# A change to a kernel

A Trainium2 kernel in raw Bass. Each change is traced through the code before it is run; then its result is given, and at the end why.

## The inputs

From the reference program:

~~~python
kernel_name = 'mk_gnn_preln_d4_gnn_r64_fdc7d8'
~~~

The reference program's inputs, by name, type and shape:

~~~text
x: float32 [50000, 128]
src: int32 [12500]
dst: int32 [12500]
L0_gnn_Ws_rel: float32 [4, 128, 128]
L0_gnn_bs_rel: float32 [4, 128]
L0_gnn_Ws_root: float32 [4, 128, 128]
L1_gnn_W1: float32 [128, 32]
L1_gnn_b1: float32 [32]
L1_gnn_W2: float32 [32, 32]
L1_gnn_b2: float32 [32]
L1_gnn_W3: float32 [32, 32]
L1_gnn_b3: float32 [32]
L1_gnn_Wlin: float32 [32, 128]
L1_gnn_blin: float32 [128]
L2_gnn_Wm1: float32 [256, 256]
L2_gnn_bm1: float32 [256]
L2_gnn_Wm2: float32 [256, 256]
L2_gnn_bm2: float32 [256]
L2_gnn_Wm3: float32 [256, 128]
L2_gnn_bm3: float32 [128]
L2_gnn_Wn1: float32 [256, 256]
L2_gnn_bn1: float32 [256]
L2_gnn_Wn2: float32 [256, 128]
L2_gnn_bn2: float32 [128]
~~~

## The kernel

This version passes the check below. Parts that the changes do not touch are left out, as marked.

~~~python
import numpy as np
import concourse.bass as bass
from concourse import mybir
from contextlib import ExitStack
F32 = mybir.dt.float32
I32 = mybir.dt.int32
U8 = mybir.dt.uint8
ALU = mybir.AluOpType
ACT = mybir.ActivationFunctionType
N = 50000
D = 128
E = 12500
HG = 32
LAYERS = 4
HOPS = 10
ALPHA = 0.1
EPS = 1e-5
P = 128
TPC = 4
CH = TPC * P
NCH = -(-E // CH)
NT = NCH * TPC
NE = NCH * CH
# ... lines 24 to 26 left out
class Events:
    def __init__(self, sem, names, chunks, lead=0):
        self.sem, self.names, self.chunks, self.lead = sem, names, chunks, lead
        self.size = len(names) * chunks
    def at(self, i, name, u, before=0):
        return i * self.size + ((self.lead - before) * self.size + self.names.index(name) * self.chunks + u + 1)
# ... lines 33 to 39 left out
    def sem(self, name):
        self.sems.append(self.nc.alloc_semaphore(name))
        return self.sems[-1]
# ... lines 43 to 45 left out
def load_weights(nc, a, sb, pb, sem):
# ... lines 47 to 50 left out
    root, rel = tile("root", [P, LAYERS, D]), tile("rel", [P, LAYERS, D])
    b_rel = tile("b_rel", [P, LAYERS])
    w1, wlin = tile("w1", [P, HG]), tile("wlin", [HG, D])
    w3t = tile("w3t", [HG, TPC, HG])
    bd2, wc = tile("bd2", [P, P]), tile("wc", [P, TPC, D])
    b3 = tile("b3", [HG, 1])
    b1row, b2row, bm3row = tile("b1row", [P, HG]), tile("b2row", [P, HG]), tile("bm3row", [P, D])
    wm1, wm2, wm3 = tile("wm1", [P, 2, 256]), tile("wm2", [P, 2, 256]), tile("wm3", [P, 2, D])
    wn1, wn2 = tile("wn1", [P, 2, 256]), tile("wn2", [P, 2, D])
# ... lines 60 to 65 left out
    power = tile("power", [P, CH // P * 2])
    with Phase(nc) as ctx:
        ps = ctx.enter_context(nc.psum_tensor("ps_setup", [P, 3, 512], F32))
# ... lines 69 to 91 left out
        for t in range(TPC):
            rows = slice(t * HG, (t + 1) * HG)
# ... lines 94 to 111 left out
        def _(pe):
            pe.wait_ge(loaded, 16 * (len(plain) + len(packed)))
            pe.wait_ge(summed, 1)
            pe.matmul(ps[:, 0, 0:D], w3t[:].rearrange("k t i -> k (t i)"), wlin[:], start=True, stop=True)
# ... lines 116 to 120 left out
        def _(dve):
# ... lines 122 to 126 left out
            dve.tensor_scalar(iso_b1[:], raw[:, 0:1], 0.5, None, ALU.mult)
            dve.tensor_scalar(iso_b2[:], raw[:, 1:2], 0.5, None, ALU.mult)
# ... lines 129 to 132 left out
            for t in range(TPC):
                g = slice(t * HG, (t + 1) * HG)
                ins = dve.tensor_copy(wc[g, t, :], ps[g, 0, 0:D])
            ins.then_inc(summed, 1)
            dve.wait_ge(summed, 2)
            dve.scalar_tensor_tensor(out=iso_b2[:], in0=ps[:, 1, 0:1], scalar=0.25, in1=iso_b2[:],
                                     op0=ALU.mult, op1=ALU.add)
            dve.tensor_tensor(bz[:], bz[:], raw[:, 2:3], ALU.add).then_inc(summed, 1)
            dve.wait_ge(summed, 3)
            dve.tensor_scalar(dst_bz[:], bz[:], 0.5, None, ALU.mult).then_inc(summed, 1)
            dve.wait_ge(folded, 2)
            dve.wait_ge(summed, 4)
            dve.scalar_tensor_tensor(out=iso_bz[:], in0=ps[:, 0, 0:1], scalar=0.25, in1=dst_bz[:],
                                     op0=ALU.mult, op1=ALU.add)
    return w
def isolated_rows(nc, a, w, name, chunks, passes, taps=None, slots=None):
    U = chunks
    whole = taps is None
    PE_ = (["t0"] + [f"l{l}" for l in range(LAYERS)] + ["tx1", "t1", "g1", "g2", "g3", "tx2", "t2", "na", "nb", "up"]
           + ["tx3"])
# ... lines 153 to 180 stand in the diff
        NTAP = 10
        if not whole:
            tap = [sb(f"tap{k}", [P, CH]) for k in range(2)]
            idx = [ctx.enter_context(nc.sbuf_tensor(f"{name}_idx{u}", [P, TPC], I32)) for u in range(U)]
            idx_in = sem("idx_in")
            tap_stored = [[sem(f"tap{k}_stored{u}") for u in range(U)] for k in range(2)]
        block = ctx.enter_context(nc.Block())
        last = passes - 1
        def wait(eng, ev, i, what, u):
            eng.wait_ge(ev.sem, ev.at(i, what, u))
        def loop(eng, body):
            if last:
                with eng.Fori(0, last) as i:
                    body(i)
            body(last)
        def row0(i, u):
            if isinstance(i, int) and whole:
                return min((i * U + u) * CH, N - CH)
            return i * (U * CH) + u * CH
        def dram(t, i, u):
            r0 = row0(i, u)
            rows = t[bass.ds(r0, CH), :] if not isinstance(r0, int) else t[r0:r0 + CH, :]
            return rows.rearrange("(p t) f -> p (t f)", t=TPC)
        @block.sync
        def _(sp):
            def body(i):
                if whole:
                    for u in range(U):
                        sp.wait_ge(x_used[u], i + 1)
                        sp.dma_start(xin[u][:], dram(a["x"], i, u)).then_inc(x_in[u], 16)
                    for u in range(U):
                        wait(sp, dve_ev, i, "o", u)
                        if not isinstance(i, int) or u < U - 1:
                            pass
                        else:
                            sp.wait_ge(stored[u - 1], 16 * (i + 2))
                        sp.dma_start(dram(a["out"], i, u), out[u][:]).then_inc(stored[u], 16)
# ... lines 218 to 224 stand in the diff
            for u in range(U):
                sp.sem_inc(stored[u], 16)
                if not whole:
                    for k in range(2):
                        sp.sem_inc(tap_stored[k][u], 16)
            loop(sp, body)
            for u in range(U):
                if whole:
                    sp.wait_ge(stored[u], 16 * passes + 16)
                else:
                    for k in range(2):
                        sp.wait_ge(tap_stored[k][u], 16 * passes * NTAP // 2 + 16)
        @block.gpsimd
        def _(pool):
            if not whole:
                def fetch(i):
                    for u in range(U):
# ... lines 242 to 245 left out
                        pool.sem_inc(held, 1)
                        for t in range(TPC):
                            pool.indirect_dma_start(
                                xin[u][:, t * D:(t + 1) * D], None, a["x"],
                                bass.IndirectOffsetOnAxis(idx[u][:, t:t + 1], 0),
                                bounds_check=bound, oob_is_err=False).then_inc(x_in[u], 16)
            bound = pool.to_reg(N - 1)
            def body(i):
                for k in range(4):
                    if k == 2 and not whole and i is not last:
                        fetch(i + 1)
                    for u in range(U):
                        wait(pool, dve_ev, i, f"ve{k}", u)
                        pool.tensor_tensor(rs[u][:], ve[u][:], w["power"][:, 0:TPC], ALU.pow).then_inc(pool_ev.sem, 1)
            if not whole:
                fetch(0)
            loop(pool, body)
        @block.tensor
        def _(pe):
# ... lines 265 to 271 stand in the diff
                done(ins)
            def back(src, u):
                for t in range(TPC):
                    c = slice(t * P, (t + 1) * P)
                    ins = pe.transpose(ps[u][:, c], src[:, c], w["ident"][:])
                done(ins)
            def body(i):
                us = range(U)
                for u in us:
                    to_features(i, u, 0)
                for l in range(LAYERS):
                    for u in us:
                        if l == 0:
                            wait(pe, act_ev, i, "h0", u)
# ... lines 286 to 292 stand in the diff
                            wait(pe, dve_ev, i, f"h{l}", u)
                            back(hT[u], u)
                for u in us:
                    wait(pe, dve_ev, i, f"h{LAYERS - 1}", u)
                    back(hT[u], u)
                for u in us:
                    to_features(i, u, 1)
                for u in us:
                    wait(pe, act_ev, i, "h1", u)
                    for t in range(TPC):
                        ins = pe.matmul(ps[u][t * HG:(t + 1) * HG, 0:P], w["w1"][:], hT[u][:, t * P:(t + 1) * P],
                                        start=True, stop=True)
                    done(ins)
                if not whole:
                    for u in us:
# ... lines 308 to 321 stand in the diff
                        wait(pe, dve_ev, i, "s2", u)
                        done(pe.transpose(ps[u][:, 0:P], xn[u][:, 0:P], w["ident"][:]))
                for u in us:
# ... lines 325 to 331 stand in the diff
                for u in us:
                    wait(pe, act_ev, i, "tT", u)
                    back(ex[u], u)
                for u in us:
                    to_features(i, u, 2)
                for b, what in ((0, "na"), (1, "nb")):
                    for u in us:
                        wait(pe, act_ev, i, "h2" if b == 0 else "na", u)
                        done(pe.matmul(ps[u][:], w["wn1"][:, 0, b * P:(b + 1) * P], hT[u][:], start=True, stop=True))
                for u in us:
                    wait(pe, act_ev, i, "nb", u)
                    for b in range(2):
                        ins = pe.matmul(ps[u][:], w["wn2"][:, b, :], nT[u][:, b, :], start=b == 0, stop=b == 1)
                    done(ins)
                for u in us:
                    wait(pe, act_ev, i, "uT", u)
                    back(em[u], u)
# ... lines 349 to 384 stand in the diff
            def done(ins):
                ins.then_inc(dve_ev.sem, 1)
            def layernorm(i, k, x, before, used=None):
                us = range(U)
                for u in us:
                    if before == "x_in":
                        dve.wait_ge(x_in[u], (16 if whole else 64) * (i + 1))
                    else:
                        wait(dve, dve_ev, i, before, u)
                    for t in range(TPC):
                        ins = dve.bn_stats(st[u][:, t, :], x[u][:, t * D:(t + 1) * D])
                        if used is not None and t == 0:
                            ins.then_inc(used[u], 1)
                    done(ins)
                wait(dve, dve_ev, i, f"st{k}", U - 1)
                dve.sem_inc(held, 1)
                for u in us:
                    for t in range(TPC):
                        ins = dve.bn_aggr(mv[u][:, t, :], st[u][:, t, :])
# ... lines 404 to 501 stand in the diff
def constants(nc, sb, n):
    c = {}
    HI = NODE_ROWS // P
    c["row_i"] = sb("c_row_i", [P, HI], I32)
    c["row"] = sb("c_row", [P, HI], F32)
    c["part_i"] = sb("c_part_i", [P, 1], I32)
    c["part"] = sb("c_part", [P, 1], F32)
    c["below"] = sb("c_below", [P, P], F32)
    c["above"] = sb("c_above", [P, P], F32)
    c["slot1"] = sb("c_slot1", [P, NT], I32)
    c["pos1"] = sb("c_pos1", [P, P], F32)
    c["pos1_i"] = sb("c_pos1_i", [P, P], I32)
    with Phase(nc) as ctx:
        counted = ctx.sem(f"iota_written{n}")
        cast = ctx.sem(f"iota_cast{n}")
        block = ctx.enter_context(nc.Block())
        @block.gpsimd
        def _(pool):
            pool.iota(c["row_i"][:], [[1, HI]], base=0, channel_multiplier=0)
            pool.iota(c["part_i"][:], [[1, 1]], base=0, channel_multiplier=1)
            pool.iota(c["slot1"][:], [[CH, NCH], [1, TPC]], base=1, channel_multiplier=TPC)
# ... lines 523 to 533 left out
def sort_edges(nc, a, w, c, pairs):
# ... lines 535 to 537 left out
    U = TPC
    with Phase(nc) as ctx:
        sb = lambda n, shape, dt=F32: ctx.enter_context(nc.sbuf_tensor("sort_" + n, shape, dt))
        sem = lambda n: ctx.sem("sort_" + n)
# ... lines 542 to 551 left out
        ring = lambda n, width, dt=F32: [sb(f"{n}{u}", [P, width], dt) for u in range(U)]
        hot_lo, hot_hi, lo_t, table = ring("hot_lo", P, BF), ring("hot_hi", HI, BF), ring("lo_t", P), ring("table", HI)
        same, looked, rank, base = ring("same", P), ring("looked", HI), ring("rank", 1), ring("base", 1)
        to, pair = ring("to", 1, I32), ring("pair", 2, I32)
# ... lines 556 to 562 left out
        hot = Events(sem("hot_made"), ["hot"], U)
        hot_used = [sem(f"hot_used{u}") for u in range(U)]
        copied, looked_up = sem("table_copied"), sem("looked_up")
        walk = Events(sem("dve_walk"), ["hot", "same", "rank", "base", "pair", "place"], U)
# ... lines 567 to 585 left out
        def _(pool):
            bound = pool.to_reg(NE)
            with pool.Fori(0, NCH) as i:
                for u in range(U):
                    pool.wait_ge(walk.sem, walk.at(i, "place", u))
                    pool.sem_inc(held, 1)
                    pool.indirect_dma_start(pairs, bass.IndirectOffsetOnAxis(to[u][:], 0), pair[u][:], None,
# ... lines 593 to 596 left out
        def _(pe):
            for u in range(U):
                pe.sem_inc(hot_used[u], 1)
# ... lines 600 to 603 left out
            pe.wait_ge(hot.sem, hot.at(0, "hot", 0))
            pe.matmul(ps_c[:, 0:HI], zero[:], hot_hi[0][:], start=True, stop=True, skip_group_check=True)
            with pe.Fori(0, NCH) as i:
                for u in range(U):
                    pe.wait_ge(hot.sem, hot.at(i, "hot", u))
# ... lines 609 to 616 left out
            with pe.Fori(0, NCH) as i:
                for u in range(U):
                    pe.wait_ge(walk.sem, walk.at(i, "hot", u))
# ... lines 620 to 624 left out
        def _(act):
            with act.Fori(0, NCH) as i:
                for u in range(U):
                    act.wait_ge(looked_up, i * U + (u + 1))
                    act.activation(table[u][:], ps_c[:, 0:HI], ACT.Identity).then_inc(copied, 1)
        @block.vector
        def _(dve):
# ... lines 632 to 668 left out
            linked(dve.tensor_tensor(upto[:], upto[:], total[:], ALU.subtract))
            dve.tensor_tensor(start[:], upto[:], ps_l[1][:, 0:HI], ALU.add).then_inc(started, 1)
            dve.wait_ge(b_in, 32)
            def tile_walk(i):
                def mine(name, u):
                    dve.wait_ge(walk.sem, walk.at(i, name, u))
                def done(ins):
                    ins.then_inc(walk.sem, 1)
                for u in range(U):
                    e = bass.ds(i * CH + u * P, P)
                    dve.tensor_scalar(lo_t[u][:], lo_b[:, e], c["part"][:], None, ALU.is_equal)
                    done(hot_rows(i, u, i * U + u))
                for u in range(U):
                    e = bass.ds(i * CH + u * P, P)
                    done(dve.tensor_scalar(same[u][:], dst_b[:, e], cols[:, 0, bass.ds(i * U + u, 1)], None,
                                           ALU.is_equal))
                for u in range(U):
                    mine("same", u)
                    done(dve.tensor_tensor_reduce(out=same[u][:], in0=same[u][:], in1=c["below"][:], scale=1.0,
                                                  scalar=1.0, op0=ALU.mult, op1=ALU.add, accum_out=rank[u][:]))
                for u in range(U):
                    dve.wait_ge(looked_up, i * U + (u + 2))
                    done(dve.tensor_tensor_reduce(out=looked[u][:], in0=ps_l[u][:, 0:HI], in1=hot_hi[u][:], scale=1.0,
                                                  scalar=0.0, op0=ALU.mult, op1=ALU.add, accum_out=base[u][:]))
                for u in range(U):
# ... lines 694 to 696 left out
                    done(dve.tensor_copy(pair[u][:, 1:2], src_c[:, bass.ds(i * U + u, 1)]))
                for u in range(U):
                    mine("base", u)
                    done(dve.tensor_tensor(to[u][:], base[u][:], rank[u][:], ALU.add))
# ... lines 701 to 703 left out
def edge_tables(nc, a, w, c, pairs, g, flat, mean_out):
    with Phase(nc) as ctx:
        t_ = lambda n, shape, dt=F32: ctx.enter_context(nc.sbuf_tensor("idx_" + n, shape, dt))
        sem = lambda n: ctx.sem("idx_" + n)
# ... lines 708 to 721 left out
        ps = [ctx.enter_context(nc.psum_tensor(f"idx_ps{k}", [P, 512], F32)) for k in range(6)]
# ... lines 723 to 773 left out
        def _(dve):
# ... lines 775 to 794 left out
            dve.tensor_tensor(f_idx[:], first[:], c["pos1"][0:NT, :], ALU.mult)
            linked(dve.tensor_tensor(l_idx[:], last[:], c["pos1"][0:NT, :], ALU.mult))
            linked(dve.tensor_scalar(far[:], last[:], -BIG, BIG, ALU.mult, ALU.add))
# ... lines 798 to 812 left out
            linked(dve.tensor_tensor(out_r[:, 2, :], l_idx[:], f_idx[:], ALU.subtract))
# ... lines 814 to 816 left out
            linked(dve.tensor_scalar(far[:], last[:], -float(FAR), float(FAR), ALU.mult, ALU.add))
# ... lines 818 to 829 left out
            dve.tensor_tensor(g["root_deg"][:], cols[:, 2, :], g["norm"][:], ALU.mult)
            dve.tensor_tensor(g["f1"][:], cols[:, 2, :], g["dinv"][:], ALU.mult)
            dve.wait_ge(b_in, 16)
            for t in range(NT):
                e = slice(t * P, (t + 1) * P)
                dve.tensor_scalar(mean[:, e], bc[:, e], cols[:, 0, t:t + 1], g["inv_deg"][:, t:t + 1],
                                  ALU.is_equal, ALU.mult)
# ... lines 837 to 841 left out
            linked(dve.tensor_scalar(tmp[:], found_f[:], 0.0, float(FAR), ALU.is_equal, ALU.mult))
# ... lines 843 to 853 left out
STAGES = {
# ... lines 855 to 859 left out
    "D": ["D_st", "D_ag", "D_ve", "D_rs", "D_nm", "D_xn", "D_t", "D_h", "D_na", "D_ra", "D_nb", "D_rb", "D_up", "D_u",
# ... lines 861 to 863 left out
class Track:
    def __init__(self, sem, names, first=0):
        self.sem, self.names, self.first = sem, names, first
    def begin(self, eng):
        if self.names:
            eng.sem_inc(self.sem, len(self.names))
    def at(self, i, name, before=0):
        n = len(self.names)
        return (i - self.first) * n + ((1 - before) * n + self.names.index(name) + 1)
def stream_tiles(sb):
    wide = lambda n: sb("all_" + n, [P, CH], F32)
# ... lines 875 to 877 left out
    b["D_n"] = sb("all_D_n", [P, 2, CH], F32)
# ... lines 879 to 884 left out
STREAM_PE = {"A": ["A_t", "A_l0", "A_l1"], "B": ["B_l2", "B_l3", "B_tx"],
             "C": ["C_t", "C_g1", "C_g2", "C_g3", "C_tx"], "D": ["D_t", "D_na", "D_nb", "D_up", "D_tx"], "E": []}
STREAM_ACT = {"A": ["A_xn", "A_h", "A_e0", "A_e1"], "B": ["B_e2", "B_e3"], "C": ["C_xn", "C_h", "C_s1", "C_s2", "C_s3"],
              "D": ["D_xn", "D_h", "D_ra", "D_rb", "D_u"], "E": ["E_xn"]}
STREAM_DVE = {"A": ["A_st", "A_ag", "A_ve", "A_nm", "A_m0", "A_h0", "A_m1", "A_h1"],
              "B": ["B_m2", "B_h2", "B_m3", "B_h3", "B_x"],
              "C": ["C_st", "C_ag", "C_ve", "C_nm", "C_x"],
              "D": ["D_st", "D_ag", "D_ve", "D_nm", "D_xa", "D_x"],
              "E": ["E_st", "E_ag", "E_ve", "E_nm", "E_o"]}
STREAM_POOL = {s: [f"{s}_rs"] if s in "ACDE" else [] for s in "ABCDE"}
class Stream:
    def __init__(self, nc, ctx, name, b, w, a, chunk0, first, ps):
        self.b, self.w, self.a, self.chunk0, self.ps = b, w, a, chunk0, ps
# ... lines 898 to 907 left out
    def wait(self, eng, e, what, i, before=0):
        t = self.tracks[e][what[0]]
        eng.wait_ge(t.sem, t.at(i, what, before))
    def mark(self, e, what, ins):
        ins.then_inc(self.tracks[e][what[0]].sem, 1)
    def rows(self, t, i, lag):
        chunk = self.chunk0 - lag + i
        r0 = min(chunk * CH, N - CH) if isinstance(i, int) else i * CH + (self.chunk0 - lag) * CH
        at = slice(r0, r0 + CH) if isinstance(r0, int) else bass.ds(r0, CH)
        return t[at, :].rearrange("(p t) f -> p (t f)", t=TPC)
def stream_sync(sp, s):
    b = s.b
    def load(stage, lag, freed):
        def step(i, active):
            s.wait(sp, *freed, i, before=1)
            sp.sem_inc(s.held, 1)
            sp.dma_start(b[stage + "_x"][:], s.rows(s.a["x"], i, lag)).then_inc(s.x_in[stage], 16)
        return step
    def store(i, active):
        s.wait(sp, "dve", "E_o", i)
        sp.sem_inc(s.held, 1)
# ... lines 929 to 932 left out
        def step(i, active):
            s.wait(pool, "dve", stage + "_ve", i)
            s.mark("pool", stage + "_rs", pool.tensor_tensor(s.b[stage + "_rs"][:], s.b[stage + "_ve"][:],
                                                             s.w["power"][:, 0:TPC], ALU.pow))
        return step
    return {f"{k}_rs": root(k) for k in "ACDE"}
def stream_tensor(pe, s):
    b, w = s.b, s.w
    steps = {}
    def turn(what, src, waits):
        def step(i, active):
            for e, v in waits:
                s.wait(pe, e, v, i)
            if what in ("A_t", "C_t", "D_t"):
                s.wait(pe, "dve", {"A": "A_h1", "C": "C_x", "D": "D_xa"}[what[0]], i, before=1)
            for t in range(TPC):
                e = slice(t * P, (t + 1) * P)
                ins = pe.transpose(s.ps[what[0]][:, e], src[:, e], w["ident"][:])
            s.mark("pe", what, ins)
        steps[what] = step
    def product(what, lhsT, rhs, waits, n=CH):
        def step(i, active):
            for e, v, before in waits:
                s.wait(pe, e, v, i, before)
            for k, (l, r) in enumerate(zip(lhsT, rhs)):
                ins = pe.matmul(s.ps[what[0]][:, 0:n], l, r, start=k == 0, stop=k == len(lhsT) - 1)
            s.mark("pe", what, ins)
        steps[what] = step
# ... lines 961 to 988 left out
def stream_scalar(act, s):
    b, w = s.b, s.w
    steps = {}
    def step(what, to, func, producer, n=CH, freed=None, **kw):
        def run(i, active):
            s.wait(act, "pe", producer, i)
            if freed:
                s.wait(act, *freed, i, before=1)
            s.mark("act", what, act.activation(to, s.ps[what[0]][:, 0:n], func, **kw))
        steps[what] = run
    def normalise(stage, x, last_use=None):
        def run(i, active):
            s.wait(act, "dve", stage + "_nm", i)
            if last_use:
                s.wait(act, *last_use, i, before=1)
            for t in range(TPC):
                e = slice(t * D, (t + 1) * D)
                ins = act.activation(b[stage + "_xn"][:, e], x[:, e], ACT.Relu, bias=b[stage + "_nm"][:, t:t + 1],
                                     scale=b[stage + "_rs"][:, t:t + 1])
            s.mark("act", stage + "_xn", ins)
        steps[stage + "_xn"] = run
    normalise("A", b["A_x"], ("dve", "A_m1"))
    normalise("C", b["B_out"], ("pe", "C_t"))
    normalise("D", b["C_out"], ("dve", "D_xa"))
    normalise("E", b["D_out"], ("dve", "E_o"))
    step("A_h", b["A_h"][:], ACT.Relu, "A_t")
    for st, l in (("A", 0), ("A", 1), ("B", 2), ("B", 3)):
        step(f"{st}_e{l}", b["A_xn" if st == "A" else "B_ex"][:], ACT.Exp, f"{st}_l{l}", bias=w["b_rel"][:, l:l + 1])
    step("C_h", b["C_h"][:], ACT.Relu, "C_t")
    step("C_s1", b["C_s"][:], ACT.Tanh, "C_g1", P, bias=w["iso_b1"][:], scale=0.5)
    step("C_s2", b["C_u"][:], ACT.Tanh, "C_g2", P, bias=w["iso_b2"][:], scale=0.25)
    step("C_s3", b["C_h"][:], ACT.Tanh, "C_g3", bias=w["iso_bz"][:], scale=0.25)
    step("D_h", b["D_h"][:], ACT.Relu, "D_t")
    step("D_ra", b["D_n"][:, 0, :], ACT.Relu, "D_na", freed=("dve", "D_x"), bias=w["bn1"][:, 0:1])
    step("D_rb", b["D_n"][:, 1, :], ACT.Relu, "D_nb", bias=w["bn1"][:, 1:2])
    step("D_u", b["D_h"][:], ACT.Identity, "D_up", bias=w["bn2h"][:])
    return steps
def stream_vector(dve, s):
    b, w = s.b, s.w
    steps = {}
    def norm(stage, x, made, turned=None):
        st, mv, ve, rs = (b[stage + n] for n in ("_st", "_mv", "_ve", "_rs"))
        def stats(i, active):
            made(i)
            for t in range(TPC):
                ins = dve.bn_stats(st[:, t, :], x[:, t * D:(t + 1) * D])
            s.mark("dve", stage + "_st", ins)
        def aggregate(i, active):
            s.wait(dve, "dve", stage + "_st", i)
            dve.sem_inc(s.held, 1)
            for t in range(TPC):
                ins = dve.bn_aggr(mv[:, t, :], st[:, t, :])
# ... lines 1041 to 1051 left out
    def simple(what, waits, op, after=None):
        def step(i, active):
            for e, v, before in waits:
                s.wait(dve, e, v, i, before)
            if after and after[1][0] in active:
                s.wait(dve, *after, i)
            s.mark("dve", what, op())
        steps[what] = step
    def elu(stage, l, ex, m, to, after=None):
# ... lines 1061 to 1070 left out
    def x1(i, active):
# ... lines 1072 to 1081 left out
    norm("D", b["C_out"], lambda i: s.wait(dve, "dve", "C_x", i, before=1))
# ... lines 1083 to 1094 left out
U = 5
# ... lines 1096 to 1131 left out
    def add(s, engine, takes, seen, after, after_last=()):
# ... lines 1133 to 1140 left out
        before = None
# ... lines 1142 to 1169 left out
    for st in stages:
        before = None
# ... lines 1172 to 1190 left out
    for s, (_, _, _, after, _) in g.items():
# ... lines 1192 to 1254 left out
def slot_pass(nc, a, w, g, kind, shared, stream_plan, table=None, ahead=None, out_table=None, xd=None,
# ... lines 1256 to 1260 left out
    width = HG if gcn else D
# ... lines 1262 to 1271 left out
    with Phase(nc) as ctx:
        def sb(n, shape, dt=F32):
            return [ctx.enter_context(nc.sbuf_tensor(f"{name}_{n}{u}", shape, dt)) for u in range(U)]
        sem = lambda n: ctx.sem(f"{name}_{n}")
# ... lines 1276 to 1278 left out
        if kind == "start":
            xr, xn = wide("xr"), wide("xn")
            rows = xn
        elif kind in ("layer", "layer3"):
            V, aggT, em = wide("V"), wide("aggT"), wide("em")
            ex, hT, xn, rows = aggT, aggT, em, em
# ... lines 1285 to 1288 left out
        elif gcn:
            V, aggT, own, bA, bB, bU = sb("V", [P, P]), wide("aggT"), *(sb(n, [P, P]) for n in ("own", "bA", "bB", "bU"))
            if kind == "gcn3":
                xr, xn = wide("xr"), wide("xn")
                ex = rows = xn
            else:
                rows = sb("rows", [P, P])
        elif kind == "edge":
            mB, mA, hT, xr, hr = sb("mB", [P, 2, CH]), sb("mA", [P, 2, CH]), wide("hT"), wide("xr"), wide("hr")
            V, aggT = half_of(mB, 0), half_of(mB, 1)
            em, ex, xn, rows = half_of(mA, 0), half_of(mA, 1), hT, hr
# ... lines 1300 to 1306 left out
        st, mv = sb("st", [P, TPC, 6]), sb("mv", [P, TPC, 2])
        ve, rs, nm = (sb(n, [P, TPC]) for n in ("ve", "rs", "nm"))
        idx = sb("idx", [P, TPC], I32)
        banks = [ctx.enter_context(nc.psum_tensor(f"{name}_ps{k}", [P, CH], F32)) for k in range(4)]
        ps = [banks[u % 4] for u in range(U)]
# ... lines 1312 to 1320 left out
        def wait(eng, e, what, i, u, before=0):
            eng.wait_ge(tracks[e][u].sem, tracks[e][u].at(i, what, before))
# ... lines 1323 to 1328 left out
        def run(eng, steps, before=None):
# ... lines 1330 to 1366 left out
        def _(sp):
            def ahead_of(i, u):
# ... lines 1369 to 1371 left out
                sp.sem_inc(held, 1)
                sp.dma_start(mean[u][:], shared["mean"][:, cols(i, u)]).then_inc(z_in[u], 16)
                sp.dma_start(V[u][:, 0:TPC * width], chunk_rows(ahead[rep], i, u)).then_inc(z_in[u], 16)
            def load(i, u):
                if has_x:
# ... lines 1377 to 1380 left out
                    sp.sem_inc(held, 1)
                    sp.dma_start(xr[u][:], chunk_rows(xd, i, u)).then_inc(x_in[u], 16)
                if kind == "edge":
                    sp.wait_ge(row_out[u], i * 16 + 16)
                    sp.sem_inc(held, 1)
                    wait(sp, "dve", "c", i, u, before=1)
                    sp.sem_inc(held, 1)
                    sp.dma_start(hr[u][:], chunk_rows(rows_in, i, u)).then_inc(x_in[u], 16)
                if gcn:
                    wait(sp, "dve", "b", i, u, before=1)
                    sp.sem_inc(held, 1)
                    sp.dma_start(own[u][:], chunk_rows(rows_in, i, u)).then_inc(x_in[u], 16)
            def store(i, u):
                if makes_x:
                    wait(sp, "dve", "st" if kind == "start" else "x", i, u)
                    sp.sem_inc(held, 1)
                    sp.dma_start(chunk_rows(xd, i, u), xr[u][:]).then_inc(x_out[u], 16)
                if kind != "last_hop":
                    wait(sp, *(("dve", "row") if "row" in steps_ else ("act", "xn")), i, u)
                    sp.sem_inc(held, 1)
                    sp.dma_start(chunk_rows(out_table[rep], i, u), rows[u][:, 0:row_width]).then_inc(row_out[u], 16)
            for u in range(U):
                sp.sem_inc(x_out[u], 16)
                if kind != "last_hop":
                    sp.sem_inc(row_out[u], 16)
            sp.sem_inc(stream.stored, 16)
# ... lines 1407 to 1411 left out
            sp.wait_ge(stream.stored, 16 + 16 * sum("E" in x for x in active_in))
        @block.gpsimd
        def _(pool):
            bound = pool.to_reg((N if kind == "start" else NE) - 1)
            begin("pool", pool)
            def gather(i, u, t):
                if t == 0:
                    if kind == "start":
                        wait(pool, "dve", "st", i, u, before=1)
# ... lines 1421 to 1425 left out
                    pool.sem_inc(held, 1)
                    if kind == "start":
                        pool.wait_ge(x_out[u], i * 16 + 16)
                        pool.sem_inc(held, 1)
                        wait(pool, "act", "xn", i, u, before=1)
                    else:
                        pool.wait_ge(z_in[u], i * 32 + 32)
                    pool.sem_inc(held, 1)
                to, sem_, of = (xr[u], x_in[u], a["x"]) if kind == "start" else (V[u], v_in[u], table[rep])
# ... lines 1435 to 1437 left out
            def root(i, u):
                wait(pool, "dve", "ve", i, u)
# ... lines 1440 to 1449 left out
        def _(pe):
            begin("pe", pe)
            first_pe = next(n for n in steps_ if engine_of(n) == "pe")
            def step(what, waits, op):
                def run_(i, u):
                    for e, v in waits:
                        if e == "v_in":
                            pe.wait_ge(v_in[u], i * 64 + 64)
                        elif e == "mean_in":
                            pe.wait_ge(z_in[u], i * 32 + 32)
                        else:
                            wait(pe, e, v, i, u)
                    if what == first_pe:
                        wait(pe, *LAST_READ[kind], i, u, before=1)
                        if u == 0:
                            wait(pe, *LAST_READ[kind], i, 4, before=1)
                        if u == 4:
                            wait(pe, *LAST_READ[kind], i, 0)
                    if what == "tr":
                        pe.sem_inc(held, 1)
                    mark("pe", u, op(i, u))
                return run_
# ... lines 1472 to 1549 left out
        def _(act):
            begin("act", act)
            def normalise(i, u):
                wait(act, "dve", "nm", i, u)
                if kind == "start":
                    act.wait_ge(row_out[u], i * 16 + 16)
                    wait(act, "pe", "t", i, u, before=1)
                for t in range(TPC):
                    e = slice(t * D, (t + 1) * D)
                    ins = act.activation(xn[u][:, e], xr[u][:, e], ACT.Relu, bias=nm[u][:, t:t + 1],
                                         scale=rs[u][:, t:t + 1])
                mark("act", u, ins)
            def step(to, func, producer, n=CH, freed=None, **kw):
                def run_(i, u):
                    wait(act, "pe", producer, i, u)
                    if kind == "gcn3" and producer == "z":
                        act.wait_ge(row_out[u], i * 16 + 16)
                        wait(act, "pe", "t", i, u, before=1)
                    if freed:
                        wait(act, *freed, i, u, before=1)
                    mark("act", u, act.activation(to(i, u), ps[u][:, 0:n], func, **kw))
                return run_
# ... lines 1572 to 1601 left out
        def _(dve):
# ... lines 1603 to 1632 left out
            def aggregate(i, u):
                wait(dve, "dve", "st", i, u)
                dve.sem_inc(held, 1)
# ... lines 1636 to 1638 left out
            def add_eps(i, u):
                wait(dve, "dve", "ag", i, u)
                wait(dve, "act", "xn", i, u, before=1)
                mark("dve", u, dve.tensor_scalar(ve[u][:], mv[u][:, :, 1], EPS, None, ALU.add))
            def shift(i, u):
                wait(dve, "pool", "rs", i, u)
                mark("dve", u, dve.scalar_tensor_tensor(out=nm[u][:], in0=mv[u][:, :, 0], scalar=-1.0, in1=rs[u][:],
                                                        op0=ALU.mult, op1=ALU.mult))
            def step(waits, op, free_rows=False):
                def run_(i, u):
                    for e, v in waits:
                        if e == "x_in":
                            dve.wait_ge(x_in[u], i * v + v)
                        else:
                            wait(dve, e, v, i, u)
                    if free_rows:
                        stored(i, u)
                    mark("dve", u, op(i, u))
                return run_
# ... lines 1658 to 1736 left out
def complete_slots(nc, YT, dst_flat):
    T = NT - 1
    with Phase(nc) as ctx:
        sb = lambda n, shape: ctx.enter_context(nc.sbuf_tensor("fix_" + n, shape, F32))
# ... lines 1741 to 1744 left out
        bc_in, done = ctx.sem("fix_dst_in"), ctx.sem("fix_done")
# ... lines 1746 to 1750 left out
        def _(dve):
# ... lines 1752 to 1754 left out
            def step(ins):
                nonlocal count
                count += 1
                ins.then_inc(done, 1)
                dve.wait_ge(done, count)
# ... lines 1760 to 1774 left out
            for c in range(NCH):
                n = min(TPC, T - c * TPC)
                u = c % 2
                at, wide = slice(c * CH, c * CH + n * P), slice(0, n * P)
# ... lines 1779 to 1784 left out
                dve.tensor_tensor(YT[:, at], YT[:, at], mask[u][:, wide], ALU.subtract).then_inc(done, 1)
# ... lines 1786 to 1792 left out
def gnn_kernel(nc, a):
    with ExitStack() as ctx:
        sb = lambda name, shape, dt: ctx.enter_context(nc.sbuf_tensor(name, shape, dt))
# ... lines 1796 to 1815 left out
        step = lambda kind, **kw: slot_pass(nc, a, w, g, kind, shared, next(plans), **kw)
# ... lines 1817 to 1849 left out
~~~

## The check

Each version is built for the chip and then run in the instruction-level simulator with its race detector on. The run must end, and the outputs must be finite and agree with the reference within bounds. A version can fail by a data race, a semaphore race, a deadlock, NaN or inf, wrong values, a read of memory that it has not written, or a refusal by the build. The simulator fills memory that was never written with NaN and refuses most reads of bytes that still belong to an earlier tile.

## Change 1, to the kernel above

~~~diff
--- before.py
+++ after.py
@@ -153,28 +153,29 @@
     if not whole:
         PE_ = ["t0", "l0", "p1", "l1", "p2", "l2", "p3", "l3", "tx1", "t1", "g1", "pg", "ps1", "g2", "ps2", "g3",
                "tx2", "t2", "na", "nb", "up", "tx3"]
-    ACT_ = ["h0", "e0", "e1", "e2", "e3", "h1", "s1", "s2", "tT", "h2", "na", "nb", "uT"]
+    ACT_ = ["xn0", "h0", "e0", "e1", "e2", "e3", "xn1", "h1", "s1", "s2", "tT", "xn2", "h2", "na", "nb", "uT", "xn3"]
     if not whole:
-        ACT_ = ["h0", "e0", "e1", "e2", "e3", "h1", "pg", "s1", "s2", "tT", "h2", "na", "nb", "uT"]
-    ln = [[f"st{k}", f"ag{k}", f"ve{k}", f"xn{k}"] for k in range(4)]
+        ACT_ = ["xn0", "h0", "q0", "e0", "q1", "e1", "q2", "e2", "q3", "e3", "xn1", "h1", "pg", "s1", "q4", "q5", "s2",
+                "q6", "tT", "xn2", "h2", "q7", "na", "nb", "uT", "xn3", "q8", "q9"]
+    ln = [[f"st{k}", f"ag{k}", f"ve{k}", f"nm{k}"] for k in range(4)]
     elu = [[f"m{l}", f"h{l}"] for l in range(LAYERS)]
     if whole:
-        DVE_ = ln[0] + sum(elu, []) + ["x1"] + ln[1] + ["x2"] + ln[2] + ["x3a", "x3"] + ln[3] + ["r", "o"]
+        DVE_ = ln[0] + sum(elu, []) + ["x1"] + ln[1] + ["x2"] + ln[2] + ["x3a", "x3"] + ln[3] + ["o"]
     else:
-        DVE_ = (ln[0] + ["q0"] + elu[0] + ["q1"] + elu[1] + ["q2"] + elu[2] + ["q3"] + elu[3] + ["x1"] + ln[1]
-                + ["q4", "s1", "q5", "s2", "q6", "x2"] + ln[2] + ["q7", "x3a", "x3"] + ln[3] + ["q8", "q9"])
+        DVE_ = ln[0] + sum(elu, []) + ["x1"] + ln[1] + ["s1", "s2", "x2"] + ln[2] + ["x3a", "x3"] + ln[3]
     with Phase(nc) as ctx:
         sb = lambda n, shape: [ctx.enter_context(nc.sbuf_tensor(f"{name}_{n}{u}", shape, F32)) for u in range(U)]
         sem = lambda n: ctx.sem(f"{name}_{n}")
         xin, xw, xn, ex, em, hT, out = (sb(n, [P, CH]) for n in ("xin", "xw", "xn", "ex", "em", "hT", "out"))
         sT, sU, nT = sb("sT", [P, P]), sb("sU", [P, P]), sb("nT", [P, 2, CH])
-        st, mv, ve, rs = sb("st", [P, TPC, 6]), sb("mv", [P, TPC, 2]), sb("ve", [P, TPC]), sb("rs", [P, TPC])
+        st, mv = sb("st", [P, TPC, 6]), sb("mv", [P, TPC, 2])
+        ve, rs, nm = (sb(n, [P, TPC]) for n in ("ve", "rs", "nm"))
         ps = [ctx.enter_context(nc.psum_tensor(f"{name}_ps{u}", [P, CH], F32)) for u in range(U)]
         x_in = [sem(f"x_in{u}") for u in range(U)]
         x_used = [sem(f"x_used{u}") for u in range(U)]
         stored = [sem(f"stored{u}") for u in range(U)]
         pe_ev = Events(sem("pe_done"), PE_, U)
-        act_ev = Events(sem("act_done"), ACT_, U)
+        act_ev = Events(sem("act_done"), ACT_, U, 1)
         dve_ev = Events(sem("dve_done"), DVE_, U)
         pool_ev = Events(sem("pool_done"), [f"rs{k}" for k in range(4)], U)
         held = sem("held")
@@ -218,7 +219,7 @@
                 else:
                     for k in range(NTAP):
                         for u in range(U):
-                            wait(sp, dve_ev, i, f"q{k}", u)
+                            wait(sp, act_ev, i, f"q{k}", u)
                             wide = taps[k].shape[1] == D
                             src = tap[k % 2][u][:] if wide else tap[k % 2][u][:, 0:P]
                             sp.dma_start(dram(taps[k], i, u), src).then_inc(tap_stored[k % 2][u], 16)
@@ -265,7 +266,7 @@
             def done(ins):
                 ins.then_inc(pe_ev.sem, 1)
             def to_features(i, u, k):
-                wait(pe, dve_ev, i, f"xn{k}", u)
+                wait(pe, act_ev, i, f"xn{k}", u)
                 for t in range(TPC):
                     c = slice(t * P, (t + 1) * P)
                     ins = pe.transpose(ps[u][:, c], xn[u][:, c], w["ident"][:])
@@ -286,7 +287,7 @@
                         else:
                             wait(pe, dve_ev, i, f"h{l - 1}", u)
                             if not whole:
-                                wait(pe, dve_ev, i, f"q{l}", u)
+                                wait(pe, act_ev, i, f"q{l}", u)
                         done(pe.matmul(ps[u][:], w["root"][:, l, :], hT[u][:], start=True, stop=True))
                     if not whole and l < LAYERS - 1:
                         for u in us:
@@ -308,14 +309,14 @@
                         wait(pe, act_ev, i, "s1", u)
                         done(pe.transpose(ps[u][:, P:2 * P], sU[u][:], w["ident"][:]))
                     for u in us:
-                        wait(pe, dve_ev, i, "q4", u)
+                        wait(pe, act_ev, i, "q4", u)
                         wait(pe, dve_ev, i, "s1", u)
                         done(pe.transpose(ps[u][:, 0:P], sU[u][:], w["ident"][:]))
                 for u in us:
                     if whole:
                         wait(pe, act_ev, i, "s1", u)
                     else:
-                        wait(pe, dve_ev, i, "q5", u)
+                        wait(pe, act_ev, i, "q5", u)
                     done(pe.matmul(ps[u][:, 0:P], w["bd2"][:], sT[u][:], start=True, stop=True))
                 if not whole:
                     for u in us:
@@ -325,7 +326,7 @@
                     if whole:
                         wait(pe, act_ev, i, "s2", u)
                     else:
-                        wait(pe, dve_ev, i, "q6", u)
+                        wait(pe, act_ev, i, "q6", u)
                     for t in range(TPC):
                         ins = pe.matmul(ps[u][:, t * P:(t + 1) * P], w["wc"][:, t, :], sU[u][:], start=True, stop=True)
                     done(ins)
@@ -349,36 +350,67 @@
             loop(pe, body)
         @block.scalar
         def _(act):
+            act.sem_inc(act_ev.sem, act_ev.size)
             def step(i, u, what, out_ap, func, producer, **kw):
                 wait(act, pe_ev, i, producer, u)
                 act.activation(out_ap, ps[u][:, 0:out_ap.shape[1]], func, **kw).then_inc(act_ev.sem, 1)
+            def normalise(i, k, x):
+                for u in range(U):
+                    wait(act, dve_ev, i, f"nm{k}", u)
+                    for t in range(TPC):
+                        c = slice(t * D, (t + 1) * D)
+                        ins = act.activation(xn[u][:, c], x[u][:, c], ACT.Relu, bias=nm[u][:, t:t + 1],
+                                             scale=rs[u][:, t:t + 1])
+                    ins.then_inc(act_ev.sem, 1)
+            def to_tap(i, k, source, waits, func=ACT.Identity, width=CH, **kw):
+                for u in range(U):
+                    for ev, what in waits:
+                        wait(act, ev, i, what, u)
+                    act.wait_ge(tap_stored[k % 2][u], i * (16 * NTAP // 2) + 16 * (k // 2 + 1))
+                    act.activation(tap[k % 2][u][:, 0:width], source(u), func, **kw).then_inc(act_ev.sem, 1)
             def body(i):
                 us = range(U)
-                for u in us:
-                    step(i, u, "h0", hT[u][:], ACT.Relu, "t0")
+                normalise(i, 0, xin)
+                for u in us:
+                    step(i, u, "h0", hT[u][:], ACT.Identity, "t0")
+                if not whole:
+                    to_tap(i, 0, lambda u: xn[u][:], [(act_ev, "xn0")])
                 for l in range(LAYERS):
+                    if l and not whole:
+                        to_tap(i, l, lambda u: ps[u][:], [(pe_ev, f"p{l}")])
                     for u in us:
                         step(i, u, f"e{l}", ex[u][:], ACT.Exp, f"l{l}", bias=w["b_rel"][:, l:l + 1])
-                for u in us:
-                    step(i, u, "h1", hT[u][:], ACT.Relu, "t1")
+                normalise(i, 1, xw)
+                for u in us:
+                    step(i, u, "h1", hT[u][:], ACT.Identity, "t1")
                 if not whole:
                     for u in us:
                         step(i, u, "pg", sU[u][:], ACT.Identity, "g1")
                 for u in us:
                     step(i, u, "s1", sT[u][:], ACT.Tanh, "g1", bias=w["iso_b1"][:], scale=0.5)
-                for u in us:
-                    if not whole:
-                        wait(act, pe_ev, i, "ps1", u)
+                if not whole:
+                    to_tap(i, 4, lambda u: ps[u][:, P:2 * P], [(pe_ev, "pg")], width=P)
+                    to_tap(i, 5, lambda u: ps[u][:, 0:P], [(pe_ev, "ps1")], width=P)
+                for u in us:
                     step(i, u, "s2", sU[u][:], ACT.Tanh, "g2", bias=w["iso_b2"][:], scale=0.25)
+                if not whole:
+                    to_tap(i, 6, lambda u: ps[u][:, 0:P], [(pe_ev, "ps2")], width=P)
                 for u in us:
                     step(i, u, "tT", ex[u][:], ACT.Tanh, "g3", bias=w["iso_bz"][:], scale=0.25)
-                for u in us:
-                    step(i, u, "h2", hT[u][:], ACT.Relu, "t2")
+                normalise(i, 2, xw)
+                for u in us:
+                    step(i, u, "h2", hT[u][:], ACT.Identity, "t2")
+                if not whole:
+                    to_tap(i, 7, lambda u: xn[u][:], [(act_ev, "xn2")])
                 for b, what in ((0, "na"), (1, "nb")):
                     for u in us:
                         step(i, u, what, nT[u][:, b, :], ACT.Relu, what, bias=w["bn1"][:, b:b + 1])
                 for u in us:
                     step(i, u, "uT", em[u][:], ACT.Identity, "up", bias=w["bn2h"][:])
+                normalise(i, 3, xw)
+                if not whole:
+                    to_tap(i, 8, lambda u: xn[u][:], [(act_ev, "xn3")])
+                    to_tap(i, 9, lambda u: xn[u][:], [(act_ev, "xn3")], scale=ALPHA)
             loop(act, body)
         @block.vector
         def _(dve):
@@ -404,98 +436,55 @@
                     done(ins)
                 for u in us:
                     wait(dve, dve_ev, i, f"ag{k}", u)
+                    if k:
+                        wait(dve, act_ev, i, f"xn{k - 1}", u)
+                    else:
+                        dve.wait_ge(act_ev.sem, act_ev.at(i, ACT_[-1], u, before=1))
                     done(dve.tensor_scalar(ve[u][:], mv[u][:, :, 1], EPS, None, ALU.add))
                 for u in us:
                     wait(dve, pool_ev, i, f"rs{k}", u)
-                    for t in range(TPC):
-                        c = slice(t * D, (t + 1) * D)
-                        ins = dve.tensor_scalar(xn[u][:, c], x[u][:, c], mv[u][:, t, 0:1], rs[u][:, t:t + 1],
-                                                ALU.subtract, ALU.mult)
-                    done(ins)
-            def to_tap(i, k, make):
-                for u in range(U):
-                    dve.wait_ge(tap_stored[k % 2][u], i * (16 * NTAP // 2) + 16 * (k // 2 + 1))
-                    done(make(u, tap[k % 2][u]))
+                    done(dve.scalar_tensor_tensor(out=nm[u][:], in0=mv[u][:, :, 0], scalar=-1.0, in1=rs[u][:],
+                                                  op0=ALU.mult, op1=ALU.mult))
             def body(i):
                 us = range(U)
                 layernorm(i, 0, xin, "x_in")
-                if not whole:
-                    def make0(u, to):
-                        wait(dve, dve_ev, i, "xn0", u)
-                        return dve.tensor_scalar(to[:], xn[u][:], 0.0, None, ALU.max)
-                    to_tap(i, 0, make0)
                 for l in range(LAYERS):
                     for u in us:
                         wait(dve, act_ev, i, f"e{l}", u)
                         done(dve.tensor_scalar(em[u][:], ex[u][:], 1.0, -1.0, ALU.min, ALU.add))
                     for u in us:
                         wait(dve, dve_ev, i, f"m{l}", u)
-                        if l > 0 or not whole:
-                            pass
                         done(dve.scalar_tensor_tensor(out=hT[u][:], in0=ps[u][:], scalar=w["b_rel"][:, l:l + 1],
                                                       in1=em[u][:], op0=ALU.add, op1=ALU.max))
-                    if not whole and l < LAYERS - 1:
-                        def make(u, to, l=l):
-                            wait(dve, pe_ev, i, f"p{l + 1}", u)
-                            return dve.tensor_copy(to[:], ps[u][:])
-                        to_tap(i, l + 1, make)
                 for u in us:
                     wait(dve, pe_ev, i, "tx1", u)
                     done(dve.tensor_tensor(xw[u][:], ps[u][:], xin[u][:], ALU.add))
                 layernorm(i, 1, xw, "x1", x_used)
                 if not whole:
-                    def make4(u, to):
-                        wait(dve, pe_ev, i, "pg", u)
-                        return dve.tensor_copy(to[:, 0:P], ps[u][:, P:2 * P])
-                    to_tap(i, 4, make4)
                     for u in us:
                         wait(dve, act_ev, i, "s1", u)
                         done(dve.tensor_scalar(sU[u][:], sT[u][:], 0.5, 0.5, ALU.mult, ALU.add))
-                    def make5(u, to):
-                        wait(dve, pe_ev, i, "ps1", u)
-                        return dve.tensor_copy(to[:, 0:P], ps[u][:, 0:P])
-                    to_tap(i, 5, make5)
                     for u in us:
                         wait(dve, act_ev, i, "s2", u)
                         done(dve.tensor_scalar(xn[u][:, 0:P], sU[u][:], 0.5, 0.5, ALU.mult, ALU.add))
-                    def make6(u, to):
-                        wait(dve, pe_ev, i, "ps2", u)
-                        return dve.tensor_copy(to[:, 0:P], ps[u][:, 0:P])
-                    to_tap(i, 6, make6)
                 for u in us:
                     wait(dve, pe_ev, i, "tx2", u)
                     done(dve.scalar_tensor_tensor(out=xw[u][:], in0=ps[u][:], scalar=0.5, in1=xw[u][:],
                                                   op0=ALU.mult, op1=ALU.add))
                 layernorm(i, 2, xw, "x2")
-                if not whole:
-                    def make7(u, to):
-                        wait(dve, dve_ev, i, "xn2", u)
-                        return dve.tensor_scalar(to[:], xn[u][:], 0.0, None, ALU.max)
-                    to_tap(i, 7, make7)
                 for u in us:
                     wait(dve, pe_ev, i, "tx3", u)
-                    done(dve.scalar_tensor_tensor(out=ex[u][:], in0=xn[u][:], scalar=0.0, in1=ps[u][:],
-                                                  op0=ALU.max, op1=ALU.add))
+                    done(dve.tensor_tensor(ex[u][:], xn[u][:], ps[u][:], ALU.add))
                 for u in us:
                     wait(dve, dve_ev, i, "x3a", u)
                     done(dve.tensor_tensor(xw[u][:], xw[u][:], ex[u][:], ALU.add))
                 layernorm(i, 3, xw, "x3")
                 if whole:
                     for u in us:
-                        wait(dve, dve_ev, i, "xn3", u)
-                        done(dve.tensor_scalar(ex[u][:], xn[u][:], 0.0, ALPHA, ALU.max, ALU.mult))
-                    for u in us:
-                        wait(dve, dve_ev, i, "r", u)
+                        wait(dve, act_ev, i, "xn3", u)
                         dve.wait_ge(stored[u], 16 * i + 16)
-                        done(dve.tensor_tensor(out[u][:], xw[u][:], ex[u][:], ALU.add))
-                else:
-                    def make8(u, to):
-                        wait(dve, dve_ev, i, "xn3", u)
-                        return dve.tensor_scalar(to[:], xn[u][:], 0.0, None, ALU.max)
-                    to_tap(i, 8, make8)
-                    def make9(u, to):
-                        return dve.tensor_scalar(to[:], xn[u][:], 0.0, ALPHA, ALU.max, ALU.mult)
-                    to_tap(i, 9, make9)
+                        done(dve.scalar_tensor_tensor(out=out[u][:], in0=xn[u][:], scalar=ALPHA, in1=xw[u][:],
+                                                      op0=ALU.mult, op1=ALU.add))
             for u in range(U):
                 dve.sem_inc(x_used[u], 1)
             loop(dve, body)
~~~

### Trace

1. The hunks, in order.
   - Name lists: `ACT_` gains `xn0..xn3`, and `q0..q9` when not whole. `DVE_` loses `xn*`, `q*` and `r`, and gains `nm*`. A new `nm` tile `[P, TPC]` appears. `act_ev` gets lead 1.
   - SP: tap stores wait on `act_ev` for `q{k}`.
   - PE: `to_features`, the layer products, `ps1`, `g2` and `g3` wait on `act_ev` for `xn{k}` or `q{k}`.
   - ScalarE: `sem_inc(act_ev.sem, act_ev.size)`, new `normalise` and `to_tap`; the `h*` copies become Identity; the explicit `ps1` wait before `s2` goes.
   - VectorE: a new wait before `ve`, `nm` in place of `xn`, taps removed, `x3a` and `o` rewritten, `r` removed.

2. Does the order of increments match `ACT_`?
   - Whole: the body issues normalise 0, h0, e0 to e3, normalise 1, h1, s1, s2, tT, normalise 2, h2, na, nb, uT, normalise 3. The list has the same 17 names in that order, each U times.
   - Not whole: xn0, h0, q0, e0, q1, e1, q2, e2, q3, e3, xn1, h1, pg, s1, q4, q5, s2, q6, tT, xn2, h2, q7, na, nb, uT, xn3, q8, q9. `if l and not whole` puts q1 to q3 ahead of e1 to e3, as the 28-name list does.
   - In `normalise` only the last of four activations increments, so each (name, u) gives one.

3. Does `DVE_` match?
   - Whole: st0, ag0, ve0, nm0, m0, h0 to h3, x1, four for ln1, x2, ln2, x3a, x3, ln3, o; the body does these.
   - Not whole adds `s1`, `s2` between ln1 and x2 and drops `o`; so does the body.
   - Each `layernorm` stage still emits four groups of U.

4. Lead arithmetic. With lead 1, `at(0, "xn0", 0)` is size + 1: the start increment plus one activation. Whole has size 17U. The VectorE wait `at(0, ACT_[-1], u, before=1)` is 16U + u + 1, at most 17U, met by the start increment alone. At i = 1 it is 33U + u + 1, which is exactly pass 0's `xn3` for u (17U + 16U + u + 1). For the last pass `i` is a Python integer and the formula is the same. Could an increment from elsewhere fill the count? Every printed increment of `act_ev.sem` comes from ScalarE, whose queue is strict FIFO per the Trainium skill's TensorE page, and the start increment precedes them. No ambiguity.

5. Who writes `nm` and `rs` before they are read? `wait(dve, pool_ev, i, f"rs{k}", u)` orders Pool's `rs` before VectorE's `nm`; `wait(act, dve_ev, i, f"nm{k}", u)` orders both before the activation. Could they be overwritten early? Pool writes the next `rs` only after `ve{k}`, and `ve{k}` waits for ScalarE's `xn{k-1}` of the same u. For k = 0 it waits for the previous pass's last event (`xn3`, or `q9`, which follows `xn3`). `nm{k}` follows that `rs`. Both overwrites are ordered.

6. `xin` and `xw`, now read by ScalarE. `xin` is read at `xn0`. In the whole form SP reloads it after `x_used`, incremented by a layernorm-1 statistic that follows `x1`; `x1` waits `tx1`, which follows h3, e3 and thus `xn0`. In the other form the guard inside `fetch` is left out, lines 242 to 245. `xw`: x2 waits `tx2`, downstream of `t1`, which waits `xn1`. x3 follows x3a, which waits `tx3`, downstream of `t2` and `xn2`. The next pass's x1 follows ve0, which waits past `xn3`. Reads follow writes because `nm{k}` comes after the statistics that waited on the producer.

7. `xn` now has ScalarE as main writer.
   - PE: `wait(pe, act_ev, i, f"xn{k}", u)`. VectorE x3a has only `tx3`, but `tx3` is downstream of `t2`, which waited `xn2`. `o` waits `xn3` directly.
   - Overwrites: xn1 follows h0 (which waited t0); xn2 follows h1 (which waited t1); xn3 follows h2 (t2), and nm3 follows x3a. Next pass's xn0 waits nm0, whose count needs every earlier VectorE increment, `o` included.
   - Not whole: VectorE writes `xn[:, 0:P]` at s2 after ScalarE's s2, past t1 and q0. PE's `ps2` reads it and precedes `tx2`; x2 waits `tx2`, nm2 follows, then xn2. Ordered.

8. PSUM, one bank per `ps[u]` (512 fp32). t0 of the next pass must not overtake x3a's read: xn0 waits nm0, after x3a. t1 follows nm1, after x1's read; t2 follows nm2, after x2. Taps: q1 reads the bank after `p1`; PE's l1 waits `q1`. In the gate section `pg` fills columns P to 2P and q4 reads them; `ps1` waits `q4`; q5 reads it; `g2` waits `q5`; s2 reads; `ps2` follows VectorE's s2, q6 reads, `g3` waits `q6`. Can a collision open between ScalarE's tap read and another engine? VectorE's s1 and s2 touch only SBUF there, so no.

9. The removed wait on `ps1` before ScalarE overwrites `sU`: is PE still reading `sU`? q5 carries `[(pe_ev, "ps1")]` for every u and precedes every s2 on the same queue. The s2 also waits `g2`, which follows. VectorE's s1 write is behind `ps1`'s own wait. Closed.

10. `ex` without `r`: e0 of the next pass rewrites `ex` after x3's read; ScalarE has waited nm0, after x3. The tT result in `ex` is read by `tx2` before x3a's write, since x2 waits `tx2`. `em` at m0 is rewritten after x3a waited `tx3`. Fine.

11. Taps and deadlock. q0 at i = 0 waits `tap_stored[0][u]` for 16, the preset. q2 needs 32: SP's store of tap 0, which waits only q0. q9 needs 80, four odd stores plus the preset. At i = 1, q0 needs 96, the preset plus five even stores. SP walks k in the order ScalarE produces. ve0 of pass 1 waits q9 of pass 0, which needs only stores of earlier taps. In both forms ScalarE's normalise k waits nm k, while VectorE at that point waits only on ScalarE work already issued: ve1 on xn0, x1 on `tx1`, x2 on tT, x3a on uT. No cycle.

12. Legality and values. Bias and scale are `[P, 1]` fp32 SBUF slices, allowed by the Trainium skill's ScalarE page, which gives `func(scale * in + bias)`; that is Relu(rs·x − mean·rs). VectorE's x3a takes one PSUM input, within the PSUM page's limit. Since `xn` is already rectified, Identity for h, `xn + ps`, and `ALPHA·xn + xw` equal the removed forms; q9 scales by ALPHA. q0, q7 and q8 copy the rectified rows, which earlier were max(xn, 0). Space grows by one tiny `[P, 4]` tile per chunk.

13. Weighing. No fault found. The riskiest new access is ScalarE's read of `rs` and `nm` against the following layernorm; the line `wait(dve, act_ev, i, f"xn{k - 1}", u)` with its `before=1` partner closes it. What remains is the left-out `fetch` guard and the size of the start increment, about which the Trainium skill does not say. The forecast is a pass.

Verdict before the run: it passes the check (chance of passing: 88 in 100).

### Result

The version failed with a data race.

~~~text
RaceCondition: Single-core race (core 0)
READ(src_sU0) without proper synchronization with prior op WRITE(src_sU0) which is DVE instruction #2114, but this READ is only synchronized with DVE instructions through #2113.
Prior Instruction I-6383 : DVE TensorScalarPtr wait:S[src_act_done]>=R[DVE_tmp_6380] out=[dt.float32@src_sU0_set:[[128, 128], [1, 128]]] in=[dt.float32@src_sT0_set:[[128, 128], [1, 128]], 0.5, 0.5] op0=AluOpType.mult reverse0=False op1=AluOpType.add reverse1=False apply_transpose=False is_tensor_scalar_addr=False is_scalar_tensor_tensor=False is_tensor_tensor_scan=False negate_second_output=False  update:S[src_dve_done]++1
Current Instruction I-4181 :  PE Matmult wait:S[src_act_done]>=R[PE_tmp_4178] out=[dt.float32@src_ps0_set+128:[[512, 128], [1, 128]]] in=[dt.float32@w_ident_set:[[128, 128], [1, 128]], dt.float32@src_sU0_set:[[128, 128], [1, 128]]] start_tensor_calc=True stop_tensor_calc=True is_transpose=True tile_size=(128, 128) tile_position=(0, 0)  update:S[src_pe_done]++1
~~~

## Trying a fix

The READ is PE's transpose of `sU[0]` into `ps0+128`, event `pg`. The WRITE, DVE instruction #2114, is VectorE's `s1`, `0.5*sT + 0.5` into `sU[0]`; PE is ordered only after DVE #2113. The transpose must read the copy that ScalarE's `pg` left in `sU`, before VectorE overwrites it. Both now wait only for ScalarE's `s1`, so either may go first. Previously `make4` made VectorE wait `pe_ev` `pg` for every chunk ahead of `s1`; moving tap 4 to ScalarE removed that order. Step 9 checks only the later `ps1`. With `sU` kept for both, a repair must hold the overwrite until PE's `pg` is done. A wait at VectorE's `s1` does so directly; waiting `q4` would add a needless dependence on tap storage. The other removed tap waits remain covered downstream.

~~~diff
--- before.py
+++ after.py
@@ -464,4 +464,5 @@
                     for u in us:
                         wait(dve, act_ev, i, "s1", u)
+                        wait(dve, pe_ev, i, "pg", u)
                         done(dve.tensor_scalar(sU[u][:], sT[u][:], 0.5, 0.5, ALU.mult, ALU.add))
                     for u in us:
~~~

VectorE's overwrite now follows PE's read for each chunk. No cycle opens: `pg` needs only ScalarE's `s1`, while `ps1` comes later and needs VectorE's `s1`. No count or tile changes. `ps1` still precedes `q5` and ScalarE's `s2`, and `ps2` precedes `q6`, so those reuses stay ordered. The left-out fetch guard and a fault hidden by this early stop remain the risks; a pass is likely. Chance of passing: 88 in 100.

The patched version passed the check.

The pass bears out that the missing order on `sU` was the only fault this check met; the patched version was not run on a chip. The added line cures the fault and keeps every part of the change. It gives up the overlap of VectorE's `s1` with PE's `pg` on one chunk, which was the race itself. Waiting for ScalarE's `q4` at the same place would also serve, since `to_tap` 4 waits `pg`.

## Why change 1 failed

The deciding rule is that semaphore waits, direct or chained, must order every cross-engine dependency, a read before a later overwrite included. It rests on the Trainium skill's page "Trainium Architecture — The Big Picture", which calls unsynced concurrent access to the same memory a real hazard. Before the change, `make4`'s wait protected the transpose. A chip could be harmed: where the overwrite wins, the transpose, and so tap 4, takes sigmoid values in place of raw ones. The failing version was not run on a chip.

The trace in hindsight. Step 9 went wrong: "VectorE's s1 write is behind `ps1`'s own wait. Closed." The direction is reversed. `wait(pe, dve_ev, i, "s1", u)` makes `ps1` follow the VectorE write; it says nothing of the earlier reader, `pg`, which also reads `sU[u][:]`. That step examined ScalarE's later overwrite of `sU` and assumed the VectorE write was covered.

Step 8 came close: it noted that VectorE's s1 and s2 "touch only SBUF there", and so dismissed them for banks without asking who still reads that SBUF.

The printed diff showed the loss: `make4`'s `wait(dve, pe_ev, i, "pg", u)` is a removed line, just above the kept loop of the `s1` write. Step 13's "No fault found" is therefore false, and it ranked the wrong access as riskiest. The semaphore counts in steps 4 and 11 recount correctly.

To carry over. When a copy moves to another engine, list each wait that it carried and check whether later work on the old queue, or work that waits on that queue, relied on it; here the tap's wait on `pg` also protected the overwrite of `sU`.
